# Two-layer graph network: masked attention, then graph convolution with residual normalisation

A Trainium2 kernel in raw Bass, and a series of changes to it. Each change is traced through the code, then its result is given.

The attention layer takes the adjacency matrix in 64 blocks of 128 rows and each block in 8 steps of 1024 columns, held in three slots of `logits`. The sync engine loads, Vector marks and masks, Pool scales by the scores, and the Scalar engine sums and exponentiates. The weights are split into fp16 high and low parts and turned by PE or by transposing DMAs into rings of four places, from which PE accumulates into `acc` in PSUM. The second layer prepares `support` and the largest entries of the first two adjacency blocks, then multiplies by the adjacency, adds the residual and normalises. Every engine runs the same periods with its own look-ahead constants, and counted semaphores order all of them.

## The inputs

The reference program's inputs, by name, type and shape:

~~~text
x: float32 [8192, 256]
adj: float32 [8192, 8192]
L0_gnn_H_v: float32 [256, 1]
L1_gnn_W: float32 [256, 256]
~~~

## The kernel

This version passes the check below. Parts that the changes do not touch are left out, as marked.

~~~python
from contextlib import ExitStack
import math
import concourse.bass as bass
from concourse import mybir
ALU = mybir.AluOpType
ACT = mybir.ActivationFunctionType
F32 = mybir.dt.float32
F16 = mybir.dt.float16
BF16 = mybir.dt.bfloat16
I32 = mybir.dt.int32
AX_X = mybir.AxisListType.X
P = 128
N = 8192
D = 256
NB = N // P
GROUP = 1024
TILES = GROUP // P
STEPS = N // GROUP
LOAD = 2048
LOADS = N // LOAD
SLOTS = 3
RING = 4
QUARTERS = 4
QUARTER = NB // QUARTERS
EPS = 1e-5
MASKED = -(2.0 ** 100)
EXP_SHIFT = 15.0 * math.log(2.0)
EARLY = 2
X_TOP = 2.0 ** 14
ROW = D + 4
def value(r, off):
    return SLOTS * r + off
def ahead(off, t, k, steps):
    more, k = divmod(k + steps, STEPS)
    return off + more, does(t, more), k
def does(t, lag):
    return t is None or 0 <= t + lag < NB
def graph_network(nc, x, adj, h_v, w, out):
    scores_row = nc.dram_tensor("scores_row", (NB, P), F32).ap()
    y_rows = nc.dram_tensor("y_rows", (N, ROW), F32).ap()
    x1_rows = nc.dram_tensor("x1_rows", (N, ROW), F32).ap()
    with ExitStack() as ctx:
        ident = ctx.enter_context(nc.sbuf_tensor("ident", [P, P], F32))
        least_sum = ctx.enter_context(nc.sbuf_tensor("least_sum", [P, 1], F32))
        attention_layer(nc, x, adj, h_v, scores_row, y_rows, ident, least_sum)
        convolution_layer(nc, adj, w, y_rows, x1_rows, out, ident, least_sum)
def attention_layer(nc, x, adj, h_v, scores_row, y_rows, ident, least_sum):
    MARK_AHEAD, SCALE_AHEAD, MASK_AHEAD, EXP_AHEAD, PARTS_AHEAD, DMA_AHEAD, PE_AHEAD = \
        17, 16, 15, 6, 4, 3, 2
    HIGH_BY_DVE = [7]
    LOW_BY_DVE = [3, 7]
    with ExitStack() as ctx:
        def sb(name, shape, dt):
            return ctx.enter_context(nc.sbuf_tensor(name, shape, dt))
        def sem(name):
            return ctx.enter_context(nc.semaphore(name))
        x_parts = sb("x_parts", [P, NB, 2, D], F16)
        scores = sb("scores", [P, N], F32)
        logits = sb("logits", [P, SLOTS, N], F32)
        absent = sb("absent", [P, 2, GROUP], BF16)
        unused = sb("unused", [P, GROUP], BF16)
        high = sb("high", [P, 2, GROUP], F16)
        wT_hi = sb("wT_hi", [P, RING, GROUP], F16)
        wT_lo = sb("wT_lo", [P, RING, GROUP], F16)
        y = sb("y", [P, SLOTS, ROW], F32)
        step_max = sb("step_max", [P, SLOTS, STEPS], F32)
        step_exp_sum = sb("step_exp_sum", [P, SLOTS, STEPS], F32)
        step_adj_sum = sb("step_adj_sum", [P, SLOTS, STEPS], F32)
        row_max = sb("row_max", [P, SLOTS], F32)
        exp_bias = sb("exp_bias", [P, SLOTS], F32)
        present = sb("present", [P, SLOTS], F32)
        adj_sum = sb("adj_sum", [P, SLOTS], F32)
        exp_sum = sb("exp_sum", [P, SLOTS], F32)
        exp_inv = sb("exp_inv", [P, SLOTS], F32)
        factor = sb("factor", [P, SLOTS], F32)
        carrier = sb("carrier", [P, 2], F32)
        stats = sb("stats", [P, 6], F32)
        mean_var = sb("mean_var", [P, 2], F32)
        x_all = logits[:, 1:3, :].rearrange("p a (t d) -> p (a t) d", d=D)
        early = wT_lo[:, :, :].rearrange("p a j -> p (a j)").bitcast(F32)
        h_row = early[:, 0:D]
        score_cols = early[:, D:D + NB]
# ... lines 83 to 88 left out
        turned = [ctx.enter_context(nc.psum_tensor(f"turned{i}", [P, GROUP], F32)) for i in range(2)]
        acc = [ctx.enter_context(nc.psum_tensor(f"acc{i}", [P, 2 * D], F32)) for i in range(SLOTS)]
# ... lines 91 to 131 left out
        tail = sem("tail")
        slots_free = sem("slots_free")
        y_ready = sem("y_ready")
        y_stored = sem("y_stored")
        y_free = sem("y_free")
        TAIL_STEPS = 7
        PAIRS = STEPS // 2
        HIGH_BY_ACT = [k for k in range(1, STEPS, 2) if k not in HIGH_BY_DVE]
        LOW_BY_POOL = [k for k in range(1, STEPS, 2) if k not in LOW_BY_DVE]
        def periods(eng, period):
            for t in (-3, -2, -1, 0):
                period(0, t, t)
            with eng.Fori(0, 20) as r:
                for off in (1, 2, 3):
                    period(r, off, None)
            for t in (61, 62, 63, 64):
                period(0, t, t)
        def static_below(r, g, n):
            return isinstance(r, int) and g < n
        def await_dma_turned(eng, r, off, k):
            eng.wait_ge(dma_turned[k % RING], 32 * (2 * value(r, off) + k // RING + 1))
        def low_place(off, k):
            return logits[:, off % SLOTS, k * GROUP:k * GROUP + GROUP // 2].bitcast(F16)
        def await_part(eng, by_dve, dve_steps, by_other, other_steps, r, off, k):
            ready, steps = (by_dve, dve_steps) if k in dve_steps else (by_other, other_steps)
            eng.wait_ge(ready, len(steps) * value(r, off) + steps.index(k) + 1)
        def make_high(eng, r, off, k):
            n = PAIRS * value(r, off) + k // 2
            if not static_below(r, n, 2):
                await_dma_turned(eng, r, off + (k - 4) // STEPS, (k - 4) % STEPS)
            eng.wait_ge(exp_done, STEPS * value(r, off) + k + 1)
            return (high[:, k // 2 % 2, :], logits[:, off % SLOTS, k * GROUP:(k + 1) * GROUP])
        def subtract_high(eng, r, off, k):
            await_part(eng, high_by_dve, HIGH_BY_DVE, high_by_act, HIGH_BY_ACT, r, off, k)
            return eng.tensor_tensor(low_place(off, k),
                                     logits[:, off % SLOTS, k * GROUP:(k + 1) * GROUP],
# ... lines 168 to 170 left out
        def _(sp):
            sp.sem_inc(y_free, SLOTS)
            def load(r, off, c):
                sp.dma_start(logits[:, off % SLOTS, c * LOAD:(c + 1) * LOAD],
                             adj[bass.ds(value(r, off) * P, P), c * LOAD:(c + 1) * LOAD]
                             ).then_inc(loaded[(off % SLOTS) * LOADS + c], 16)
            def prepare():
# ... lines 178 to 180 left out
                for q in range(QUARTERS):
                    rows = slice(q * QUARTER, (q + 1) * QUARTER)
                    sp.dma_start(x_all[:, rows, :], view[:, rows, :]).then_inc(x_in[q], 16)
                for c in range(LOADS):
                    load(0, 0, c)
# ... lines 186 to 197 left out
            def store(r, off):
                sp.wait_ge(y_ready, value(r, off) + 1)
                sp.sem_inc(carried, 1)
                sp.dma_start(y_rows[bass.ds(value(r, off) * P, P), :],
                             y[:, off % SLOTS, :]).then_inc(y_stored, 16)
            def turn(r, off, k):
                await_part(sp, low_by_dve, LOW_BY_DVE, low_by_pool, LOW_BY_POOL, r, off, k)
                sp.sem_inc(carried, 1)
                g = STEPS * value(r, off) + k
                if not static_below(r, g, RING):
                    sp.wait_ge(multiplied, g - RING + 1)
                    sp.sem_inc(carried, 1)
                for to, of in ((wT_hi, high[:, k // 2 % 2, :]), (wT_lo, low_place(off, k))):
                    sp.dma_start_transpose(to[:, k % RING, :].rearrange("p (t i) -> p t i", i=P), of
                                           ).then_inc(dma_turned[k % RING], 16)
            def period(r, off, t):
                if t == -3:
                    prepare()
                for k in range(STEPS):
                    o, there, kk = ahead(off, t, k, DMA_AHEAD)
                    if there and kk % 2 == 1:
                        turn(r, o, kk)
                    if k == 1 and does(t, 0):
                        sp.wait_ge(y_free, value(r, off) + 1)
                        sp.sem_inc(carried, 1)
                        sp.dma_start(y[:, off % SLOTS, 0:D], x[bass.ds(value(r, off) * P, P), :]
                                     ).then_inc(x_loaded[off % SLOTS], 16)
                    if k % 2 == 0 and does(t, 0) and does(t, SLOTS):
                        sp.wait_ge(pe_turned, PAIRS * value(r, off) + k // 2 + 1)
                        sp.sem_inc(carried, 1)
                        await_dma_turned(sp, r, off, k + 1)
                        sp.sem_inc(carried, 1)
                        load(r, off + SLOTS, k // 2)
                    if k == 7 and does(t, -1):
                        store(r, off - 1)
                if does(t, -1):
                    sp.wait_ge(y_stored, 16 * value(r, off))
                    sp.sem_inc(y_free, 1)
            periods(sp, period)
        @block.gpsimd
        def _(pool):
# ... lines 239 to 242 left out
            def period(r, off, t):
                for k in range(STEPS):
                    o, there, _ = ahead(off, t, k, SCALE_AHEAD)
                    if there:
                        part = logits[:, o % SLOTS, k * GROUP:(k + 1) * GROUP]
                        if t == -2 and k % 2 == 0:
                            pool.wait_ge(scores_in[k // 2], 16)
                        pool.wait_ge(marked, STEPS * value(r, o) + k + 1)
                        pool.wait_ge(adj_summed, STEPS * value(r, o) + k + 1)
                        pool.tensor_tensor(part, part, scores[:, k * GROUP:(k + 1) * GROUP],
                                           ALU.mult).then_inc(scaled, 1)
                    o, there, kk = ahead(off, t, k, PARTS_AHEAD)
                    if there and kk in LOW_BY_POOL:
                        subtract_high(pool, r, o, kk).then_inc(low_by_pool, 1)
            periods(pool, period)
        @block.scalar
        def _(act):
# ... lines 260 to 264 left out
            act.wait_ge(bound_ready, 1)
            act.activation(small[:, 2:3], small[:, 1:2], ACT.Sqrt).then_inc(rooted, 1)
            def x_high_part(q):
                rows = slice(q * QUARTER, (q + 1) * QUARTER)
                if q == 0:
                    act.wait_ge(gains_ready, 1)
                act.activation(x_parts[:, rows, 0, :], x_all[:, rows, :], ACT.Copy,
                               scale=gains[:, 0:1]).then_inc(x_high, 1)
            def sum_adj(r, off, k):
                u, g = off % SLOTS, STEPS * value(r, off) + k
                if k % 2 == 0:
                    act.wait_ge(loaded[u * LOADS + k // 2], 16 * (r + off // SLOTS + 1))
                if not static_below(r, g, 1):
                    act.wait_ge(adj_summed, g)
                act.activation(unused[:, :], logits[:, u, k * GROUP:(k + 1) * GROUP], ACT.Identity,
                               accum_out=step_adj_sum[:, u, k:k + 1]).then_inc(adj_summed, 1)
            def exponentiate(r, off, k):
                u = off % SLOTS
                part = logits[:, u, k * GROUP:(k + 1) * GROUP]
                if k == 0:
                    act.wait_ge(bias_ready, value(r, off) + 1)
                    act.wait_ge(slots_free, value(r, off) + 1)
                act.activation(part, part, ACT.Exp, bias=exp_bias[:, u:u + 1],
                               accum_out=step_exp_sum[:, u, k:k + 1]).then_inc(exp_done, 1)
            def high_from_psum(r, off, k):
                g = STEPS * value(r, off) + k
                act.wait_ge(pe_turned, PAIRS * value(r, off) + k // 2 + 1)
                if not static_below(r, g, RING):
                    act.wait_ge(multiplied, g - RING + 1)
                act.activation(wT_hi[:, k % RING, :], turned[k // 2 % 2][:, :],
                               ACT.Copy).then_inc(hi_ready, 1)
            def period(r, off, t):
                for k in range(STEPS):
                    o, there, kk = ahead(off, t, k, MARK_AHEAD)
                    if there:
                        sum_adj(r, o, kk)
                    if t == -2 and k % 2 == 1:
                        x_high_part(k // 2)
                    o, there, kk = ahead(off, t, k, PE_AHEAD)
                    if there and kk % 2 == 0:
                        high_from_psum(r, o, kk)
                    o, there, kk = ahead(off, t, k, PARTS_AHEAD)
                    if there and kk in HIGH_BY_ACT:
                        to, of = make_high(act, r, o, kk)
                        act.activation(to, of, ACT.Copy).then_inc(high_by_act, 1)
                    o, there, kk = ahead(off, t, k, EXP_AHEAD)
                    if there:
                        exponentiate(r, o, kk)
            periods(act, period)
        @block.vector
        def _(dve):
            dve.sem_inc(slots_free, SLOTS)
            dve.memset(least_sum[:, :], 3.0e38).then_inc(least_started, 1)
            dve.memset(ones, 1.0)
            links = [0]
            def then(ins):
                links[0] += 1
                ins.then_inc(chain, 1)
                dve.wait_ge(chain, links[0])
            dve.wait_ge(h_in, 16)
# ... lines 325 to 332 left out
            dve.wait_ge(squared, QUARTERS)
            dve.tensor_reduce(top[:, :], squares[:, :], AX_X, ALU.max).then_inc(topped, 1)
            dve.wait_ge(scores_turn, 1)
            dve.tensor_copy(score_rows, scores_turned[0:NB, 0:P]).then_inc(score_rows_ready, 1)
# ... lines 337 to 347 left out
            dve.wait_ge(gain_spread, 1)
            dve.tensor_copy(gains[:, :], spread).then_inc(gains_ready, 1)
            dve.wait_ge(gains_ready, 1)
            def x_low_part(q):
                dve.wait_ge(x_high, q + 1)
                rows = slice(q * QUARTER, (q + 1) * QUARTER)
                dve.scalar_tensor_tensor(out=x_parts[:, rows, 1, :], in0=x_all[:, rows, :],
                                         scalar=gains[:, 0:1], in1=x_parts[:, rows, 0, :],
                                         op0=ALU.mult, op1=ALU.subtract).then_inc(x_low, 1)
            def mark(r, off, k):
                u, g = off % SLOTS, STEPS * value(r, off) + k
                if k % 2 == 0:
                    dve.wait_ge(loaded[u * LOADS + k // 2], 16 * (r + off // SLOTS + 1))
                if not static_below(r, g, 2):
                    dve.wait_ge(masked, g - 1)
                dve.tensor_scalar(absent[:, k % 2, :], logits[:, u, k * GROUP:(k + 1) * GROUP],
                                  0.0, MASKED, ALU.is_equal, ALU.mult).then_inc(marked, 1)
            def mask(r, off, k):
                u, g = off % SLOTS, STEPS * value(r, off) + k
                part = logits[:, u, k * GROUP:(k + 1) * GROUP]
                dve.wait_ge(marked, g + 1)
                dve.wait_ge(scaled, g + 1)
                dve.memset(carrier[:, k % 2:k % 2 + 1], 0.0)
                dve.tensor_tensor_reduce(part, part, absent[:, k % 2, :], 1.0, 2 * MASKED,
                                         ALU.add, ALU.max,
                                         step_max[:, u, k:k + 1]).then_inc(masked, 1)
            def finish_max(r, off):
                u, b = off % SLOTS, value(r, off)
                dve.wait_ge(masked, STEPS * b + STEPS)
                dve.tensor_reduce(row_max[:, u:u + 1], step_max[:, u, :], AX_X,
                                  ALU.max).then_inc(max_found, 1)
                dve.wait_ge(adj_summed, STEPS * b + STEPS)
                dve.tensor_reduce(adj_sum[:, u:u + 1], step_adj_sum[:, u, :], AX_X, ALU.add)
                dve.wait_ge(max_found, b + 1)
                dve.tensor_scalar(present[:, u:u + 1], row_max[:, u:u + 1], MASKED / 2,
                                  gains[:, 1:2], ALU.is_gt, ALU.mult)
                dve.tensor_scalar(exp_bias[:, u:u + 1], row_max[:, u:u + 1], -1.0, EXP_SHIFT,
                                  ALU.mult, ALU.add).then_inc(bias_ready, 1)
            def low_from_psum(r, off, k):
                dve.wait_ge(hi_ready, PAIRS * value(r, off) + k // 2 + 1)
                dve.tensor_tensor(wT_lo[:, k % RING, :], turned[k // 2 % 2][:, :],
                                  wT_hi[:, k % RING, :], ALU.subtract).then_inc(lo_ready, 1)
            def finish_block(r, off):
                u, b = off % SLOTS, value(r, off)
                def follows(ins, n):
                    ins.then_inc(tail, 1)
                    dve.wait_ge(tail, TAIL_STEPS * b + n)
                dve.wait_ge(exp_done, STEPS * b + STEPS)
                dve.wait_ge(bias_ready, b + 1)
                follows(dve.tensor_reduce(exp_sum[:, u:u + 1], step_exp_sum[:, u, :], AX_X,
                                          ALU.add), 1)
                follows(dve.reciprocal(exp_inv[:, u:u + 1], exp_sum[:, u:u + 1]), 2)
                dve.wait_ge(x_loaded[u], 16 * (r + off // SLOTS + 1))
                dve.tensor_scalar(y[:, u, D:D + 1], adj_sum[:, u:u + 1], 1.0, None, ALU.add)
                dve.tensor_tensor(least_sum[:, :], least_sum[:, :], adj_sum[:, u:u + 1], ALU.min)
                follows(dve.tensor_tensor(factor[:, u:u + 1], exp_inv[:, u:u + 1],
                                          present[:, u:u + 1], ALU.mult), 3)
                dve.wait_ge(multiplied, STEPS * b + STEPS)
                follows(dve.scalar_tensor_tensor(out=y[:, u, 0:D], in0=acc[u][:, D:2 * D],
                                                 scalar=factor[:, u:u + 1], in1=y[:, u, 0:D],
                                                 op0=ALU.mult, op1=ALU.add), 4)
                follows(dve.scalar_tensor_tensor(out=y[:, u, 0:D], in0=acc[u][:, 0:D],
                                                 scalar=factor[:, u:u + 1], in1=y[:, u, 0:D],
                                                 op0=ALU.mult, op1=ALU.add), 5)
                follows(dve.bn_stats(stats[:, :], y[:, u, 0:D]), 6)
                dve.memset(y[:, u, D + 3:D + 4], 0.0)
                follows(dve.bn_aggr(mean_var[:, :], stats[:, :]), 7)
                dve.tensor_scalar(y[:, u, D + 1:D + 2], mean_var[:, 1:2], EPS, None, ALU.add)
                dve.tensor_copy(y[:, u, D + 2:D + 3], mean_var[:, 0:1]).then_inc(y_ready, 1)
                dve.sem_inc(slots_free, 1)
            def period(r, off, t):
                for k in range(STEPS):
                    o, there, kk = ahead(off, t, k, MASK_AHEAD)
                    if there:
                        mask(r, o, kk)
                        if kk == STEPS - 1:
                            finish_max(r, o)
                    o, there, kk = ahead(off, t, k, MARK_AHEAD)
                    if there:
                        mark(r, o, kk)
                    if t == -2 and k % 2 == 1:
                        x_low_part(k // 2)
                    o, there, kk = ahead(off, t, k, PE_AHEAD)
                    if there and kk % 2 == 0:
                        low_from_psum(r, o, kk)
                    o, there, kk = ahead(off, t, k, PARTS_AHEAD)
                    if there and kk in HIGH_BY_DVE:
                        to, of = make_high(dve, r, o, kk)
                        dve.tensor_copy(to, of).then_inc(high_by_dve, 1)
                    if there and kk in LOW_BY_DVE:
                        subtract_high(dve, r, o, kk).then_inc(low_by_dve, 1)
                    if k == 4 and does(t, -1):
                        finish_block(r, off - 1)
            periods(dve, period)
        @block.tensor
        def _(pe):
            pe.wait_ge(ident_ready, 1)
            pe.wait_ge(scored, NB)
            pe.transpose(scores_turned[0:NB, 0:P], score_cols, ident[:, :]
# ... lines 447 to 452 left out
            def turn(r, off, k):
                m = PAIRS * value(r, off) + k // 2
                pe.wait_ge(exp_done, STEPS * value(r, off) + k + 1)
                if not static_below(r, m, 2):
                    pe.wait_ge(lo_ready, m - 1)
# ... lines 458 to 462 left out
            def period(r, off, t):
                if does(t, 0):
                    if t == 0:
                        pe.wait_ge(x_low, QUARTERS)
                    pe.wait_ge(slots_free, value(r, off) + 1)
                for k in range(STEPS):
                    o, there, kk = ahead(off, t, k, PE_AHEAD)
                    if there and kk % 2 == 0:
                        turn(r, o, kk)
                    if not does(t, 0):
                        continue
                    if k % 2 == 0:
                        pe.wait_ge(lo_ready, PAIRS * value(r, off) + k // 2 + 1)
                    else:
                        await_dma_turned(pe, r, off, k)
                    for i in range(TILES):
                        j = k * TILES + i
                        tile = slice(i * P, (i + 1) * P)
                        pe.matmul(acc[off % SLOTS][:, :], wT_hi[:, k % RING, tile],
                                  x_parts[:, j, :, :].rearrange("p a d -> p (a d)"),
                                  start=(j == 0), stop=(j == NB - 1), skip_group_check=True)
                        mm = pe.matmul(acc[off % SLOTS][:, D:2 * D], wT_lo[:, k % RING, tile],
                                       x_parts[:, j, 0, :], start=False, stop=(j == NB - 1),
                                       skip_group_check=True)
                    mm.then_inc(multiplied, 1)
            periods(pe, period)
def convolution_layer(nc, adj, w, y_rows, x1_rows, out, ident, least_sum):
    with ExitStack() as ctx:
        def sb(name, shape, dt):
            return ctx.enter_context(nc.sbuf_tensor(name, shape, dt))
        support = sb("support", [P, NB, 2, D], F16)
        rows = sb("rows", [P, SLOTS, N], F32)
        step_top = sb("step_top", [P, SLOTS, STEPS], F32)
        prepare_support(nc, adj, w, y_rows, x1_rows, ident, least_sum, support, rows, step_top)
        aggregate(nc, adj, x1_rows, out, ident, support, rows, step_top)
def prepare_support(nc, adj, w, y_rows, x1_rows, ident, least_sum, support, rows, step_top):
    BUFS = 4
    PAIR = 2
    PAIRS = NB // PAIR
    LOOPS = 5
    LAST = 3 + LOOPS * BUFS
    LATE = LOOPS * GROUP
    with ExitStack() as ctx:
        def sb(name, shape, dt):
            return ctx.enter_context(nc.sbuf_tensor(name, shape, dt))
        def sem(name):
            return ctx.enter_context(nc.semaphore(name))
# ... lines 510 to 523 left out
        w_turned = ctx.enter_context(nc.psum_tensor("w_turned", [P, 2 * D], F32))
        extremes_turned = ctx.enter_context(nc.psum_tensor("extremes_turned", [P, 512], F32))
        spread = extremes_turned[:, 2 * P:2 * P + 2]
        turned = [ctx.enter_context(nc.psum_tensor(f"x1_turned{i}", [P, PAIR * D], F32))
                  for i in range(2)]
        product = [ctx.enter_context(nc.psum_tensor(f"product{i}", [P, PAIR * D], F32))
# ... lines 530 to 555 left out
        def periods(eng, period, before={}):
            for t in (-3, -2, -1, 0, 1, 2):
                if t in before:
                    before[t]()
                period(0, t, t)
            with eng.Fori(0, LOOPS) as r:
                for off in (3, 4, 5, 6):
                    period(r, off, None)
            for t in range(LAST, PAIRS + 1):
                period(0, t, t)
# ... lines 566 to 569 left out
        def await_x1_place(eng, r, off, t):
            if t is None or t + 2 >= BUFS:
# ... lines 572 to 574 left out
                eng.wait_ge(support_lo, done)
        def support_part(m, a, part):
            return support[:, bass.ds(m * PAIR + a, 1), part, :].rearrange("p a d -> p (a d)")
        block = ctx.enter_context(nc.Block())
        @block.sync
        def _(sp):
            sp.dma_start(w_in[:, :, :], w.rearrange("(a p) d -> p a d", p=P)).then_inc(w_loaded, 16)
            def load(r, off):
                sp.dma_start(y[:, off % BUFS, :, :], pair_of(y_rows, BUFS * r + off)
                             ).then_inc(loaded[off % BUFS], 16)
            def period(r, off, t):
                m = BUFS * r + off
                if t == -3:
                    for b in range(BUFS):
                        load(0, b)
                if has(t, 2):
                    u = (off + 2) % BUFS
                    sp.wait_ge(x1_by_dve, m + 3)
                    sp.wait_ge(x1_by_act, m + 3)
                    if has(t, 2 + BUFS):
                        load(r, off + 2 + BUFS)
                    sp.wait_ge(factors_ready, m + 3)
                    sp.dma_start(pair_of(x1_rows, m + 2), x1[:, u, :, :]
                                 ).then_inc(x1_stored[u], 16)
                if t is None and off - 3 < EARLY:
                    i = off - 3
                    sp.dma_start(rows[:, i, bass.ds(r * GROUP, GROUP)],
                                 adj[i * P:(i + 1) * P, bass.ds(r * GROUP, GROUP)]
                                 ).then_inc(fetched[i], 16)
                if t in (LAST, LAST + 3):
                    i = (t - LAST) // 3
                    sp.dma_start(rows[:, i, LATE:], adj[i * P:(i + 1) * P, LATE:]
                                 ).then_inc(fetched[i], 16)
            periods(sp, period)
            for i in range(BUFS):
                sp.wait_ge(x1_stored[i], 16 * (PAIRS // BUFS))
        @block.scalar
        def _(act):
            def root_of_bound():
                act.wait_ge(bound_squared, 1)
                act.activation(small[:, 3:4], small[:, 2:3], ACT.Sqrt).then_inc(bound_ready, 1)
            def period(r, off, t):
                m = BUFS * r + off
# ... lines 618 to 647 left out
        def _(dve):
            links = [0]
            def follows(ins):
                links[0] += 1
                ins.then_inc(chain, 1)
                dve.wait_ge(chain, links[0])
# ... lines 654 to 689 left out
            def make_factors(u):
                dve.tensor_scalar(x1[:, u, :, D:D + 1], dinv[:, u, :, 0:1], gains[:, 0:1], None,
                                  ALU.mult)
                dve.tensor_scalar(x1[:, u, :, D + 1:D + 2], dinv[:, u, :, 0:1], gains[:, 1:2], None,
                                  ALU.mult).then_inc(factors_ready, 1)
            def period(r, off, t):
                m = BUFS * r + off
                if has(t, 3):
                    u = (off + 3) % BUFS
                    dve.wait_ge(rooted, m + 4)
                    if t is None or t + 3 >= BUFS:
                        dve.wait_ge(factors_ready, m + 3 - BUFS + 1)
                        dve.wait_ge(x1_by_act, m + 3 - BUFS + 1)
                    dve.reciprocal(dinv[:, u, :, :], root[:, u, :, :]).then_inc(inverted, 1)
                if has(t, 2):
                    u = (off + 2) % BUFS
# ... lines 706 to 719 left out
                if has(t, -1):
                    dve.wait_ge(support_hi, m)
                    for a in range(PAIR):
                        ins = dve.scalar_tensor_tensor(
# ... lines 724 to 726 left out
                            in1=support_part(m - 1, a, 0), op0=ALU.mult, op1=ALU.subtract)
                    ins.then_inc(support_lo, 1)
                if t is None and off - 5 in range(EARLY):
                    i = off - 5
                    dve.wait_ge(fetched[i], 16 * (r + 1))
                    dve.tensor_reduce(step_top[:, i, bass.ds(r, 1)],
                                      rows[:, i, bass.ds(r * GROUP, GROUP)],
                                      AX_X, ALU.max, apply_absolute_value=True)
                if t is not None and t >= LAST + 2 and t - (LAST + 2) < EARLY * (STEPS - LOOPS):
                    i, k = divmod(t - (LAST + 2), STEPS - LOOPS)
                    k += LOOPS
                    dve.wait_ge(fetched[i], 16 * (LOOPS + 1))
                    dve.tensor_reduce(step_top[:, i, k:k + 1],
                                      rows[:, i, k * GROUP:(k + 1) * GROUP],
                                      AX_X, ALU.max, apply_absolute_value=True)
            periods(dve, period, {0: find_gain})
        @block.tensor
        def _(pe):
            pe.wait_ge(w_loaded, 16)
            for k in range(2):
                for i in range(2):
                    mm = pe.transpose(w_turned[:, k * D + i * P:k * D + (i + 1) * P],
                                      w_in[:, i, k * P:(k + 1) * P], ident[:, :])
# ... lines 750 to 753 left out
                    mm = pe.transpose(extremes_turned[0:1, i * P:(i + 1) * P], extremes[:, i:i + 1],
                                      ident[:, :])
                mm.then_inc(extremes_turn, 1)
                pe.wait_ge(w_ready, 1)
            def spread_gains():
                pe.wait_ge(gain_pair, 1)
                pe.matmul(spread, ones[:, :], small[:, 6:8], start=True, stop=True
                          ).then_inc(gain_spread, 1)
            def period(r, off, t):
                m = BUFS * r + off
                if has(t, 1):
                    pe.wait_ge(x1_by_dve, m + 2)
                    pe.wait_ge(x1_by_act, m + 2)
# ... lines 767 to 787 left out
def aggregate(nc, adj, x1_rows, out, ident, support, rows, step_top):
    BY_PE = {2: 0, 4: 1, 7: 0}
    PE_ORDER = sorted(BY_PE)
    BY_DMA = [k for k in range(STEPS) if k not in BY_PE]
    PARTS_AHEAD, DMA_AHEAD, PE_AHEAD = 4, 3, 2
    with ExitStack() as ctx:
        def sb(name, shape, dt):
            return ctx.enter_context(nc.sbuf_tensor(name, shape, dt))
        def sem(name):
            return ctx.enter_context(nc.semaphore(name))
# ... lines 798 to 816 left out
        turned = [ctx.enter_context(nc.psum_tensor(f"a_turned{i}", [P, 2 * GROUP], F16)) for i in range(2)]
        acc = [ctx.enter_context(nc.psum_tensor(f"a_acc{i}", [P, 2 * D], F32)) for i in range(SLOTS)]
# ... lines 819 to 839 left out
        TAIL_STEPS = 6
        SCALING_STEPS = 4
        def periods(eng, period):
            for t in (-1, 0):
                period(0, t, t)
            with eng.Fori(0, 20) as r:
                for off in (1, 2, 3):
                    period(r, off, None)
            for t in (61, 62, 63, 64):
                period(0, t, t)
# ... lines 850 to 860 left out
            def load(r, off, c):
                sp.dma_start(rows[:, off % SLOTS, c * LOAD:(c + 1) * LOAD],
                             adj[bass.ds(value(r, off) * P, P), c * LOAD:(c + 1) * LOAD]
                             ).then_inc(loaded[(off % SLOTS) * LOADS + c], 16)
# ... lines 865 to 875 left out
            def period(r, off, t):
                if does(t, 0):
                    sp.wait_ge(slots_free, value(r, off) + 1)
                    sp.dma_start(x1[:, off % SLOTS, :], x1_rows[bass.ds(value(r, off) * P, P), :]
                                 ).then_inc(x1_loaded[off % SLOTS], 16)
                for k in range(STEPS):
                    o, there, kk = ahead(off, t, k, DMA_AHEAD)
                    if there and kk in BY_DMA:
                        turn(r, o, kk)
                    if t == -1 and k >= STEPS - LOADS:
                        for b in range(EARLY, SLOTS):
                            load(0, b, k - (STEPS - LOADS))
                    if k % 2 == 1 and does(t, 0) and does(t, SLOTS):
                        sp.wait_ge(lo_ready, STEPS * value(r, off) + k + 1)
                        load(r, off + SLOTS, k // 2)
                    if k == 5 and does(t, -1):
                        b = value(r, off - 1)
                        sp.wait_ge(tail, TAIL_STEPS * b + TAIL_STEPS)
                        sp.dma_start(out[bass.ds(b * P, P), :], result[:, (off - 1) % SLOTS, :]
                                     ).then_inc(stored, 16)
                if does(t, -1):
                    sp.wait_ge(stored, 16 * value(r, off))
                    sp.sem_inc(result_free, 1)
# ... lines 899 to 917 left out
            def period(r, off, t):
                for k in range(STEPS):
                    o, there, kk = ahead(off, t, k, PARTS_AHEAD)
                    if there:
                        high_part(r, o, kk)
                    o, there, kk = ahead(off, t, k, PE_AHEAD)
                    if there and kk in BY_PE:
                        evacuate(r, o, kk)
                    if does(t, -1) and k == 3:
                        u, b = (off - 1) % SLOTS, value(r, off - 1)
                        act.wait_ge(totalled, b + 1)
                        act.wait_ge(x1_loaded[u], 16 * (r + (off - 1) // SLOTS + 1))
                        act.activation(message[:, u, :], total[:, :], ACT.Relu,
                                       scale=x1[:, u, D + 1:D + 2]).then_inc(message_ready, 1)
                    if does(t, -1) and k == 4:
                        act.wait_ge(varied, value(r, off - 1) + 1)
                        act.activation(root[:, :], mean_var[:, 1:2], ACT.Sqrt,
                                       bias=eps[:, 0:1]).then_inc(rooted, 1)
            periods(act, period)
        @block.vector
        def _(dve):
# ... lines 939 to 948 left out
            def find_scale(r, off):
                u, b = off % SLOTS, value(r, off)
                def follows(ins, n):
                    ins.then_inc(scaling, 1)
                    dve.wait_ge(scaling, SCALING_STEPS * b + n)
                if not (isinstance(r, int) and b < EARLY):
                    dve.wait_ge(topped, STEPS * (b - EARLY + 1))
                follows(dve.tensor_reduce(top[:, u, 0:1], step_top[:, u, :], AX_X, ALU.max), 1)
                follows(dve.tensor_scalar(top[:, u, 0:1], top[:, u, 0:1], 2.0 ** -100, None,
                                          ALU.max), 2)
                follows(dve.tensor_scalar(top[:, u, 1:2].bitcast(I32), top[:, u, 0:1].bitcast(I32),
                                          0x7F800000, None, ALU.bitwise_and), 3)
                follows(dve.reciprocal(top[:, u, 2:3], top[:, u, 1:2]), 4)
                dve.tensor_scalar(inv_scale[:, u:u + 1], top[:, u, 1:2], 1.0 / X_TOP, None, ALU.mult)
                dve.tensor_scalar(scale[:, u:u + 1], top[:, u, 2:3], X_TOP, None,
                                  ALU.mult).then_inc(scale_ready, 1)
            def low_part(r, off, k):
# ... lines 966 to 968 left out
                dve.scalar_tensor_tensor(out=parts[:, k % RING, 1, :],
                                         in0=rows[:, u, k * GROUP:(k + 1) * GROUP],
                                         scalar=scale[:, u:u + 1], in1=parts[:, k % RING, 0, :],
                                         op0=ALU.mult, op1=ALU.subtract).then_inc(lo_ready, 1)
            def add_parts(r, off):
                u, b = off % SLOTS, value(r, off)
                hi = support[:, bass.ds(b, 1), 0, :].rearrange("p a d -> p (a d)")
                lo = support[:, bass.ds(b, 1), 1, :].rearrange("p a d -> p (a d)")
                dve.tensor_tensor(own[:, :], hi, lo, ALU.add).then_inc(tail, 1)
                dve.wait_ge(multiplied, STEPS * b + STEPS)
                dve.wait_ge(tail, TAIL_STEPS * b + 1)
                dve.scalar_tensor_tensor(out=total_lo[:, :], in0=acc[u][:, D:2 * D],
                                         scalar=inv_scale[:, u:u + 1], in1=own[:, :],
                                         op0=ALU.mult, op1=ALU.add).then_inc(tail, 1)
                dve.wait_ge(tail, TAIL_STEPS * b + 2)
                dve.scalar_tensor_tensor(out=total[:, :], in0=acc[u][:, 0:D],
                                         scalar=inv_scale[:, u:u + 1], in1=total_lo[:, :],
                                         op0=ALU.mult, op1=ALU.add).then_inc(totalled, 1)
            def add_residual(r, off):
                u, b = off % SLOTS, value(r, off)
                dve.wait_ge(message_ready, b + 1)
                dve.tensor_tensor(y[:, :], message[:, u, :], x1[:, u, 0:D],
                                  ALU.add).then_inc(tail, 1)
                dve.wait_ge(tail, TAIL_STEPS * b + 3)
                dve.bn_stats(stats[:, :], y[:, :]).then_inc(tail, 1)
                dve.wait_ge(tail, TAIL_STEPS * b + 4)
                dve.memset(carrier[:, :], 0.0)
                dve.bn_aggr(mean_var[:, :], stats[:, :]).then_inc(varied, 1)
            def normalise(r, off):
                u, b = off % SLOTS, value(r, off)
                dve.wait_ge(rooted, b + 1)
                dve.reciprocal(rstd[:, :], root[:, :]).then_inc(tail, 1)
                dve.wait_ge(tail, TAIL_STEPS * b + 5)
                dve.wait_ge(result_free, b + 1)
                dve.tensor_scalar(result[:, u, :], y[:, :], mean_var[:, 0:1], rstd[:, 0:1],
                                  ALU.subtract, ALU.mult).then_inc(tail, 1)
                dve.sem_inc(slots_free, 1)
            def period(r, off, t):
                if t == -1:
                    find_scale(0, 0)
                for k in range(STEPS):
                    o, there, kk = ahead(off, t, k, PARTS_AHEAD)
                    if there:
                        low_part(r, o, kk)
                    if does(t, 2) and t != -1:
                        find_top(r, off + 2, k)
                    if does(t, -1):
                        if k == 2:
                            add_parts(r, off - 1)
                        if k == 3:
                            add_residual(r, off - 1)
                        if k == 4:
                            normalise(r, off - 1)
                if does(t, 2):
                    find_scale(r, off + 2)
            periods(dve, period)
        @block.tensor
        def _(pe):
            pe.wait_ge(ident16_ready, 1)
            def turn(r, off, k):
# ... lines 1029 to 1044 left out
            def period(r, off, t):
                if does(t, 0):
                    pe.wait_ge(slots_free, value(r, off) + 1)
                for k in range(STEPS):
                    o, there, kk = ahead(off, t, k, PE_AHEAD)
                    if there and kk in BY_PE:
                        turn(r, o, kk)
                    if not does(t, 0):
                        continue
                    turned_by(r, off, k)
                    for i in range(TILES):
                        j = k * TILES + i
                        tile = slice(i * P, (i + 1) * P)
                        pe.matmul(acc[off % SLOTS][:, :], aT[:, k % RING, 0, tile],
                                  support[:, j, :, :].rearrange("p a d -> p (a d)"),
                                  start=(j == 0), stop=(j == NB - 1), skip_group_check=True)
                        mm = pe.matmul(acc[off % SLOTS][:, D:2 * D], aT[:, k % RING, 1, tile],
                                       support[:, j, 0, :], start=False, stop=(j == NB - 1),
                                       skip_group_check=True)
                    mm.then_inc(multiplied, 1)
            periods(pe, period)
def kernel(**inputs):
# ... lines 1067 to 1071 left out
    for name in ("x", "adj", "L0_gnn_H_v", "L1_gnn_W"):
        a = np.ascontiguousarray(inputs[name])
        arrays[f"in_{name}"] = a
        args.append(nc.dram_tensor(f"in_{name}", a.shape, mybir.dt.from_np(a.dtype),
                                   kind="ExternalInput").ap())
    out = nc.dram_tensor("out_0", (N, D), F32, kind="ExternalOutput").ap()
# ... lines 1078 to 1081 left out
~~~

## The check

Each version is built for the chip and then run in the instruction-level simulator with its race detector on. The run must end, and the outputs must be finite and agree with the reference within bounds. A version can fail by a data race (a PSUM bank conflict among them), a semaphore race, a deadlock, NaN or inf, wrong values, a read of memory that it has not written, or a refusal by the build. The simulator fills memory that was never written with NaN and refuses most reads of bytes that still belong to an earlier tile.

## Change 1, to the kernel above

~~~diff
--- before.py
+++ after.py
@@ -45,8 +45,9 @@
         attention_layer(nc, x, adj, h_v, scores_row, y_rows, ident, least_sum)
         convolution_layer(nc, adj, w, y_rows, x1_rows, out, ident, least_sum)
 def attention_layer(nc, x, adj, h_v, scores_row, y_rows, ident, least_sum):
-    MARK_AHEAD, SCALE_AHEAD, MASK_AHEAD, EXP_AHEAD, PARTS_AHEAD, DMA_AHEAD, PE_AHEAD = \
-        17, 16, 15, 6, 4, 3, 2
+    MARK_AHEAD, SUM_AHEAD, SCALE_AHEAD, MASK_AHEAD = 18, 17, 16, 15
+    EXP_AHEAD, PARTS_AHEAD, DMA_AHEAD, PE_AHEAD = 6, 4, 3, 2
+    MARKS = 3
     HIGH_BY_DVE = [7]
     LOW_BY_DVE = [3, 7]
     with ExitStack() as ctx:
@@ -57,8 +58,7 @@
         x_parts = sb("x_parts", [P, NB, 2, D], F16)
         scores = sb("scores", [P, N], F32)
         logits = sb("logits", [P, SLOTS, N], F32)
-        absent = sb("absent", [P, 2, GROUP], BF16)
-        unused = sb("unused", [P, GROUP], BF16)
+        absent = sb("absent", [P, MARKS, GROUP], BF16)
         high = sb("high", [P, 2, GROUP], F16)
         wT_hi = sb("wT_hi", [P, RING, GROUP], F16)
         wT_lo = sb("wT_lo", [P, RING, GROUP], F16)
@@ -150,6 +150,8 @@
             return isinstance(r, int) and g < n
         def await_dma_turned(eng, r, off, k):
             eng.wait_ge(dma_turned[k % RING], 32 * (2 * value(r, off) + k // RING + 1))
+        def mark_place(off, k):
+            return (off * STEPS + k) % MARKS
         def low_place(off, k):
             return logits[:, off % SLOTS, k * GROUP:k * GROUP + GROUP // 2].bitcast(F16)
         def await_part(eng, by_dve, dve_steps, by_other, other_steps, r, off, k):
@@ -227,6 +229,8 @@
                         sp.sem_inc(carried, 1)
                         await_dma_turned(sp, r, off, k + 1)
                         sp.sem_inc(carried, 1)
+                        sp.wait_ge(adj_summed, STEPS * value(r, off) + k + SUM_AHEAD + 1)
+                        sp.sem_inc(carried, 1)
                         load(r, off + SLOTS, k // 2)
                     if k == 7 and does(t, -1):
                         store(r, off - 1)
@@ -270,13 +274,19 @@
                     act.wait_ge(gains_ready, 1)
                 act.activation(x_parts[:, rows, 0, :], x_all[:, rows, :], ACT.Copy,
                                scale=gains[:, 0:1]).then_inc(x_high, 1)
-            def sum_adj(r, off, k):
+            def unused_place(r, off, t, k):
+                o, there, kk = ahead(off, t, k, 2 - (k + 1) % 2)
+                if not there:
+                    return wT_hi[:, RING - 1, :].bitcast(BF16)
+                await_part(act, low_by_dve, LOW_BY_DVE, low_by_pool, LOW_BY_POOL, r, o, kk)
+                return logits[:, o % SLOTS, kk * GROUP + GROUP // 2:(kk + 1) * GROUP].bitcast(BF16)
+            def sum_adj(r, off, k, unused):
                 u, g = off % SLOTS, STEPS * value(r, off) + k
                 if k % 2 == 0:
                     act.wait_ge(loaded[u * LOADS + k // 2], 16 * (r + off // SLOTS + 1))
                 if not static_below(r, g, 1):
                     act.wait_ge(adj_summed, g)
-                act.activation(unused[:, :], logits[:, u, k * GROUP:(k + 1) * GROUP], ACT.Identity,
+                act.activation(unused, logits[:, u, k * GROUP:(k + 1) * GROUP], ACT.Identity,
                                accum_out=step_adj_sum[:, u, k:k + 1]).then_inc(adj_summed, 1)
             def exponentiate(r, off, k):
                 u = off % SLOTS
@@ -295,9 +305,9 @@
                                ACT.Copy).then_inc(hi_ready, 1)
             def period(r, off, t):
                 for k in range(STEPS):
-                    o, there, kk = ahead(off, t, k, MARK_AHEAD)
+                    o, there, kk = ahead(off, t, k, SUM_AHEAD)
                     if there:
-                        sum_adj(r, o, kk)
+                        sum_adj(r, o, kk, unused_place(r, off, t, k))
                     if t == -2 and k % 2 == 1:
                         x_high_part(k // 2)
                     o, there, kk = ahead(off, t, k, PE_AHEAD)
@@ -358,9 +368,9 @@
                 u, g = off % SLOTS, STEPS * value(r, off) + k
                 if k % 2 == 0:
                     dve.wait_ge(loaded[u * LOADS + k // 2], 16 * (r + off // SLOTS + 1))
-                if not static_below(r, g, 2):
-                    dve.wait_ge(masked, g - 1)
-                dve.tensor_scalar(absent[:, k % 2, :], logits[:, u, k * GROUP:(k + 1) * GROUP],
+                if not static_below(r, g, MARKS):
+                    dve.wait_ge(masked, g - MARKS + 1)
+                dve.tensor_scalar(absent[:, mark_place(off, k), :], logits[:, u, k * GROUP:(k + 1) * GROUP],
                                   0.0, MASKED, ALU.is_equal, ALU.mult).then_inc(marked, 1)
             def mask(r, off, k):
                 u, g = off % SLOTS, STEPS * value(r, off) + k
@@ -368,7 +378,7 @@
                 dve.wait_ge(marked, g + 1)
                 dve.wait_ge(scaled, g + 1)
                 dve.memset(carrier[:, k % 2:k % 2 + 1], 0.0)
-                dve.tensor_tensor_reduce(part, part, absent[:, k % 2, :], 1.0, 2 * MASKED,
+                dve.tensor_tensor_reduce(part, part, absent[:, mark_place(off, k), :], 1.0, 2 * MASKED,
                                          ALU.add, ALU.max,
                                          step_max[:, u, k:k + 1]).then_inc(masked, 1)
             def finish_max(r, off):
~~~

The change marks one step further ahead with three `absent` places, and sends the discarded output of `sum_adj` to consumed halves of `logits` instead of `unused`. Two things are to be checked: whether each `carrier` column is rewritten in `mask` only after its previous `memset` is known to be complete, through the last block, and whether every place from `unused_place` has no pending reader or writer.

`mask` of step g clears column `k % 2` of `carrier`, so it rewrites the column of step g - 2. `mask(g)` is now followed by `mark(g + 3)`, which waits for `masked` g + 1, and this orders the memsets while marks last. Steps run to 511; the last mark follows `mask` of 508 and waits for 509. Step 511 rewrites column 1 of step 509, which needs `masked` 510. Its own `marked` 512 comes from the mark issued just ahead of step 509's memset, and `scaled` 512 from Pool work behind that mark. `hi_ready` and `high_by_act` reach only block 62, and through them Vector learns of no mask later than 506. The two writes of `carrier` are unordered: a data race, though both store 0.0 and a chip would keep the same bytes.

`unused_place` awaits `low_by_dve` or `low_by_pool` of an odd step, then gives its upper half; `low_place` is the lower half. `adj_summed` orders successive sums and the next `load`. The early fallback, `wT_hi` place 3, is next written by `turn` of step 3, behind a `high_by_act` that follows those sums. This place holds.

Verdict: it fails with a data race.

Result: the version failed with a data race.

~~~text
RaceCondition: Single-core race (core 0)
WRITE(carrier) without proper synchronization with prior op WRITE(carrier) which is DVE instruction #3601, but this WRITE is only synchronized with DVE instructions through #3600.
Prior Instruction I-2473 : DVE Memset wait:S[scaled]>=510 out=[dt.float32@carrier_set+1:[[2, 128], [1, 1]]] mode=Const constant=0 
Current Instruction I-2485 : DVE Memset wait:S[scaled]>=512 out=[dt.float32@carrier_set+1:[[2, 128], [1, 1]]] mode=Const constant=0 
~~~

## Change 2, to the kernel above

This one passes the check and is taken as given; a later change starts from it.

~~~diff
--- before.py
+++ after.py
@@ -45,8 +45,9 @@
         attention_layer(nc, x, adj, h_v, scores_row, y_rows, ident, least_sum)
         convolution_layer(nc, adj, w, y_rows, x1_rows, out, ident, least_sum)
 def attention_layer(nc, x, adj, h_v, scores_row, y_rows, ident, least_sum):
-    MARK_AHEAD, SCALE_AHEAD, MASK_AHEAD, EXP_AHEAD, PARTS_AHEAD, DMA_AHEAD, PE_AHEAD = \
-        17, 16, 15, 6, 4, 3, 2
+    MARK_AHEAD, SUM_AHEAD, SCALE_AHEAD, MASK_AHEAD = 18, 17, 16, 15
+    EXP_AHEAD, PARTS_AHEAD, DMA_AHEAD, PE_AHEAD = 6, 4, 3, 2
+    MARKS = 3
     HIGH_BY_DVE = [7]
     LOW_BY_DVE = [3, 7]
     with ExitStack() as ctx:
@@ -57,8 +58,7 @@
         x_parts = sb("x_parts", [P, NB, 2, D], F16)
         scores = sb("scores", [P, N], F32)
         logits = sb("logits", [P, SLOTS, N], F32)
-        absent = sb("absent", [P, 2, GROUP], BF16)
-        unused = sb("unused", [P, GROUP], BF16)
+        absent = sb("absent", [P, MARKS, GROUP], BF16)
         high = sb("high", [P, 2, GROUP], F16)
         wT_hi = sb("wT_hi", [P, RING, GROUP], F16)
         wT_lo = sb("wT_lo", [P, RING, GROUP], F16)
@@ -73,7 +73,7 @@
         exp_sum = sb("exp_sum", [P, SLOTS], F32)
         exp_inv = sb("exp_inv", [P, SLOTS], F32)
         factor = sb("factor", [P, SLOTS], F32)
-        carrier = sb("carrier", [P, 2], F32)
+        carrier = sb("carrier", [P, STEPS], F32)
         stats = sb("stats", [P, 6], F32)
         mean_var = sb("mean_var", [P, 2], F32)
         x_all = logits[:, 1:3, :].rearrange("p a (t d) -> p (a t) d", d=D)
@@ -150,6 +150,8 @@
             return isinstance(r, int) and g < n
         def await_dma_turned(eng, r, off, k):
             eng.wait_ge(dma_turned[k % RING], 32 * (2 * value(r, off) + k // RING + 1))
+        def mark_place(off, k):
+            return (off * STEPS + k) % MARKS
         def low_place(off, k):
             return logits[:, off % SLOTS, k * GROUP:k * GROUP + GROUP // 2].bitcast(F16)
         def await_part(eng, by_dve, dve_steps, by_other, other_steps, r, off, k):
@@ -227,6 +229,8 @@
                         sp.sem_inc(carried, 1)
                         await_dma_turned(sp, r, off, k + 1)
                         sp.sem_inc(carried, 1)
+                        sp.wait_ge(adj_summed, STEPS * value(r, off) + k + SUM_AHEAD + 1)
+                        sp.sem_inc(carried, 1)
                         load(r, off + SLOTS, k // 2)
                     if k == 7 and does(t, -1):
                         store(r, off - 1)
@@ -270,7 +274,13 @@
                     act.wait_ge(gains_ready, 1)
                 act.activation(x_parts[:, rows, 0, :], x_all[:, rows, :], ACT.Copy,
                                scale=gains[:, 0:1]).then_inc(x_high, 1)
-            def sum_adj(r, off, k):
+            def unused_place(r, off, t, k):
+                o, there, kk = ahead(off, t, k, 2 - (k + 1) % 2)
+                if not there:
+                    return wT_hi[:, RING - 1, :].bitcast(BF16)
+                await_part(act, low_by_dve, LOW_BY_DVE, low_by_pool, LOW_BY_POOL, r, o, kk)
+                return logits[:, o % SLOTS, kk * GROUP + GROUP // 2:(kk + 1) * GROUP].bitcast(BF16)
+            def sum_adj(r, off, k, unused):
                 u, g = off % SLOTS, STEPS * value(r, off) + k
                 if k % 2 == 0:
                     act.wait_ge(loaded[u * LOADS + k // 2], 16 * (r + off // SLOTS + 1))
@@ -295,9 +305,9 @@
                                ACT.Copy).then_inc(hi_ready, 1)
             def period(r, off, t):
                 for k in range(STEPS):
-                    o, there, kk = ahead(off, t, k, MARK_AHEAD)
+                    o, there, kk = ahead(off, t, k, SUM_AHEAD)
                     if there:
-                        sum_adj(r, o, kk)
+                        sum_adj(r, o, kk, unused_place(r, off, t, k))
                     if t == -2 and k % 2 == 1:
                         x_high_part(k // 2)
                     o, there, kk = ahead(off, t, k, PE_AHEAD)
@@ -358,17 +368,17 @@
                 u, g = off % SLOTS, STEPS * value(r, off) + k
                 if k % 2 == 0:
                     dve.wait_ge(loaded[u * LOADS + k // 2], 16 * (r + off // SLOTS + 1))
-                if not static_below(r, g, 2):
-                    dve.wait_ge(masked, g - 1)
-                dve.tensor_scalar(absent[:, k % 2, :], logits[:, u, k * GROUP:(k + 1) * GROUP],
+                if not static_below(r, g, MARKS):
+                    dve.wait_ge(masked, g - MARKS + 1)
+                dve.tensor_scalar(absent[:, mark_place(off, k), :], logits[:, u, k * GROUP:(k + 1) * GROUP],
                                   0.0, MASKED, ALU.is_equal, ALU.mult).then_inc(marked, 1)
             def mask(r, off, k):
                 u, g = off % SLOTS, STEPS * value(r, off) + k
                 part = logits[:, u, k * GROUP:(k + 1) * GROUP]
                 dve.wait_ge(marked, g + 1)
                 dve.wait_ge(scaled, g + 1)
-                dve.memset(carrier[:, k % 2:k % 2 + 1], 0.0)
-                dve.tensor_tensor_reduce(part, part, absent[:, k % 2, :], 1.0, 2 * MASKED,
+                dve.memset(carrier[:, k:k + 1], 0.0)
+                dve.tensor_tensor_reduce(part, part, absent[:, mark_place(off, k), :], 1.0, 2 * MASKED,
                                          ALU.add, ALU.max,
                                          step_max[:, u, k:k + 1]).then_inc(masked, 1)
             def finish_max(r, off):
~~~

## Change 3, on top of change 2

This one passes the check and is taken as given; some later changes start from it.

~~~diff
--- before.py
+++ after.py
@@ -286,7 +286,7 @@
                     act.wait_ge(loaded[u * LOADS + k // 2], 16 * (r + off // SLOTS + 1))
                 if not static_below(r, g, 1):
                     act.wait_ge(adj_summed, g)
-                act.activation(unused[:, :], logits[:, u, k * GROUP:(k + 1) * GROUP], ACT.Identity,
+                act.activation(unused, logits[:, u, k * GROUP:(k + 1) * GROUP], ACT.Identity,
                                accum_out=step_adj_sum[:, u, k:k + 1]).then_inc(adj_summed, 1)
             def exponentiate(r, off, k):
                 u = off % SLOTS
~~~

## Change 4, on top of change 3

~~~diff
--- before.py
+++ after.py
@@ -74,6 +74,7 @@
         exp_inv = sb("exp_inv", [P, SLOTS], F32)
         factor = sb("factor", [P, SLOTS], F32)
         carrier = sb("carrier", [P, STEPS], F32)
+        tail_carrier = sb("tail_carrier", [P, 1], F32)
         stats = sb("stats", [P, 6], F32)
         mean_var = sb("mean_var", [P, 2], F32)
         x_all = logits[:, 1:3, :].rearrange("p a (t d) -> p (a t) d", d=D)
@@ -135,6 +136,7 @@
         y_stored = sem("y_stored")
         y_free = sem("y_free")
         TAIL_STEPS = 7
+        TAIL_FROM = 2
         PAIRS = STEPS // 2
         HIGH_BY_ACT = [k for k in range(1, STEPS, 2) if k not in HIGH_BY_DVE]
         LOW_BY_POOL = [k for k in range(1, STEPS, 2) if k not in LOW_BY_DVE]
@@ -397,34 +399,43 @@
                 dve.wait_ge(hi_ready, PAIRS * value(r, off) + k // 2 + 1)
                 dve.tensor_tensor(wT_lo[:, k % RING, :], turned[k // 2 % 2][:, :],
                                   wT_hi[:, k % RING, :], ALU.subtract).then_inc(lo_ready, 1)
-            def finish_block(r, off):
+            def finish_block(r, off, n):
                 u, b = off % SLOTS, value(r, off)
-                def follows(ins, n):
-                    ins.then_inc(tail, 1)
+                if n:
                     dve.wait_ge(tail, TAIL_STEPS * b + n)
-                dve.wait_ge(exp_done, STEPS * b + STEPS)
-                dve.wait_ge(bias_ready, b + 1)
-                follows(dve.tensor_reduce(exp_sum[:, u:u + 1], step_exp_sum[:, u, :], AX_X,
-                                          ALU.add), 1)
-                follows(dve.reciprocal(exp_inv[:, u:u + 1], exp_sum[:, u:u + 1]), 2)
-                dve.wait_ge(x_loaded[u], 16 * (r + off // SLOTS + 1))
-                dve.tensor_scalar(y[:, u, D:D + 1], adj_sum[:, u:u + 1], 1.0, None, ALU.add)
-                dve.tensor_tensor(least_sum[:, :], least_sum[:, :], adj_sum[:, u:u + 1], ALU.min)
-                follows(dve.tensor_tensor(factor[:, u:u + 1], exp_inv[:, u:u + 1],
-                                          present[:, u:u + 1], ALU.mult), 3)
-                dve.wait_ge(multiplied, STEPS * b + STEPS)
-                follows(dve.scalar_tensor_tensor(out=y[:, u, 0:D], in0=acc[u][:, D:2 * D],
-                                                 scalar=factor[:, u:u + 1], in1=y[:, u, 0:D],
-                                                 op0=ALU.mult, op1=ALU.add), 4)
-                follows(dve.scalar_tensor_tensor(out=y[:, u, 0:D], in0=acc[u][:, 0:D],
-                                                 scalar=factor[:, u:u + 1], in1=y[:, u, 0:D],
-                                                 op0=ALU.mult, op1=ALU.add), 5)
-                follows(dve.bn_stats(stats[:, :], y[:, u, 0:D]), 6)
-                dve.memset(y[:, u, D + 3:D + 4], 0.0)
-                follows(dve.bn_aggr(mean_var[:, :], stats[:, :]), 7)
-                dve.tensor_scalar(y[:, u, D + 1:D + 2], mean_var[:, 1:2], EPS, None, ALU.add)
-                dve.tensor_copy(y[:, u, D + 2:D + 3], mean_var[:, 0:1]).then_inc(y_ready, 1)
-                dve.sem_inc(slots_free, 1)
+                if n == 0:
+                    dve.wait_ge(exp_done, STEPS * b + STEPS)
+                    dve.wait_ge(bias_ready, b + 1)
+                    dve.tensor_reduce(exp_sum[:, u:u + 1], step_exp_sum[:, u, :], AX_X,
+                                      ALU.add).then_inc(tail, 1)
+                elif n == 1:
+                    dve.reciprocal(exp_inv[:, u:u + 1], exp_sum[:, u:u + 1]).then_inc(tail, 1)
+                    dve.wait_ge(x_loaded[u], 16 * (r + off // SLOTS + 1))
+                    dve.tensor_scalar(y[:, u, D:D + 1], adj_sum[:, u:u + 1], 1.0, None, ALU.add)
+                    dve.tensor_tensor(least_sum[:, :], least_sum[:, :], adj_sum[:, u:u + 1],
+                                      ALU.min)
+                elif n == 2:
+                    dve.tensor_tensor(factor[:, u:u + 1], exp_inv[:, u:u + 1],
+                                      present[:, u:u + 1], ALU.mult).then_inc(tail, 1)
+                elif n == 3:
+                    dve.wait_ge(multiplied, STEPS * b + STEPS)
+                    dve.scalar_tensor_tensor(out=y[:, u, 0:D], in0=acc[u][:, D:2 * D],
+                                             scalar=factor[:, u:u + 1], in1=y[:, u, 0:D],
+                                             op0=ALU.mult, op1=ALU.add).then_inc(tail, 1)
+                elif n == 4:
+                    dve.scalar_tensor_tensor(out=y[:, u, 0:D], in0=acc[u][:, 0:D],
+                                             scalar=factor[:, u:u + 1], in1=y[:, u, 0:D],
+                                             op0=ALU.mult, op1=ALU.add).then_inc(tail, 1)
+                elif n == 5:
+                    dve.bn_stats(stats[:, :], y[:, u, 0:D]).then_inc(tail, 1)
+                    dve.memset(y[:, u, D + 3:D + 4], 0.0)
+                elif n == 6:
+                    dve.memset(tail_carrier[:, :], 0.0)
+                    dve.bn_aggr(mean_var[:, :], stats[:, :]).then_inc(tail, 1)
+                else:
+                    dve.tensor_scalar(y[:, u, D + 1:D + 2], mean_var[:, 1:2], EPS, None, ALU.add)
+                    dve.tensor_copy(y[:, u, D + 2:D + 3], mean_var[:, 0:1]).then_inc(y_ready, 1)
+                    dve.sem_inc(slots_free, 1)
             def period(r, off, t):
                 for k in range(STEPS):
                     o, there, kk = ahead(off, t, k, MASK_AHEAD)
@@ -432,6 +443,8 @@
                         mask(r, o, kk)
                         if kk == STEPS - 1:
                             finish_max(r, o)
+                    if TAIL_FROM <= k < TAIL_FROM + 4 and does(t, -1):
+                        finish_block(r, off - 1, 2 * (k - TAIL_FROM))
                     o, there, kk = ahead(off, t, k, MARK_AHEAD)
                     if there:
                         mark(r, o, kk)
@@ -444,10 +457,10 @@
                     if there and kk in HIGH_BY_DVE:
                         to, of = make_high(dve, r, o, kk)
                         dve.tensor_copy(to, of).then_inc(high_by_dve, 1)
+                    if TAIL_FROM <= k < TAIL_FROM + 4 and does(t, -1):
+                        finish_block(r, off - 1, 2 * (k - TAIL_FROM) + 1)
                     if there and kk in LOW_BY_DVE:
                         subtract_high(dve, r, o, kk).then_inc(low_by_dve, 1)
-                    if k == 4 and does(t, -1):
-                        finish_block(r, off - 1)
             periods(dve, period)
         @block.tensor
         def _(pe):
~~~

The change cuts `finish_block` into eight pieces spread over steps 2 to 5 of a period, and adds `tail_carrier`. Two things are to be checked: whether the wait on `multiplied` at its new step needs nothing that the vector engine issues later, and whether each piece's wait on `tail` covers every earlier result that it reads or overwrites.

Piece 3 holds `dve.wait_ge(multiplied, STEPS * b + STEPS)` and stands at `k` 3 of period b + 1, which is Vector step 8b + 11. The count 8b + 8 is PE's last step of block b. PE needs the transposes of step 7, issued after `low_by_dve` from Vector step 8b + 3 (`PARTS_AHEAD` 4), and `lo_ready` of step 6 from 8b + 4 (`PE_AHEAD` 2). On the way PE turns step 0 of block b + 1, whose exponential needs `bias_ready` from `finish_max` at Vector step 8b. All are issued before 8b + 11, so the wait closes no circle.

Pieces 0 to 6 raise `tail` once each, 7 per block, and piece n waits for 7b + n, the increment of piece n - 1. Thus `exp_sum`, `exp_inv`, `factor`, both updates of `y`, `stats` and `mean_var` are each complete before the next piece uses them. Piece 0 waits for `exp_done` and `bias_ready`. The former `tail_carrier` memset stands ahead of the `bn_aggr` counted at 7b, which the previous block's piece 7 awaited. `slots_free` rises after 7b + 7, with both reads of `acc[u]` done.

Verdict: it passes the check.

Result: the version passed the check.

## Change 5, on top of change 3

~~~diff
--- before.py
+++ after.py
@@ -229,8 +229,6 @@
                         sp.sem_inc(carried, 1)
                         await_dma_turned(sp, r, off, k + 1)
                         sp.sem_inc(carried, 1)
-                        sp.wait_ge(adj_summed, STEPS * value(r, off) + k + SUM_AHEAD + 1)
-                        sp.sem_inc(carried, 1)
                         load(r, off + SLOTS, k // 2)
                     if k == 7 and does(t, -1):
                         store(r, off - 1)
~~~

The change removes the sync engine's wait on `adj_summed`, with the `carried` increment after it, before `load(r, off + SLOTS, k // 2)`. Two things are to be checked: whether the remaining waits order the load after every `sum_adj` write to the halves of `logits` that it refills, and whether no wait depends on the number of increments of `carried`.

At `t == 0`, `k` 0 the sync engine issues `load(r, off + SLOTS, k // 2)` for block 3: slot 0, columns 0 to 2047. Its remaining waits are `pe_turned` 1 and `dma_turned[1]` 32; earlier in that step `turn` of step 3 awaited `low_by_dve` 1. That chain reaches ACT through `high_by_act` 2, the high part of step 3, which ACT issues at `t == -1`, `k` 7 behind sum 16.

At its own `t == 0`, `k` 0 ACT issues sum 17. `unused_place` looks 1 step ahead, to step 1 of block 0, and awaits only `low_by_pool` 1. The discarded output goes to slot 0, columns 1536 to 2047, inside the loaded range. Sum 17 stands behind everything the load has waited for, so the two writes of `logits` are unordered, a data race. If the load lands first, the sum overwrites adjacency of block 3, on a chip too.

`carried` occurs in the printed lines only in `sp.sem_inc(carried, 1)`; a load now makes two such increments instead of three. The load's condition does not compare it, so the fault is the missing order on `adj_summed`.

Verdict: it fails with a data race.

Result: the version failed with a data race.

~~~text
RaceCondition: Single-core race (core 0)
WRITE(logits) without proper synchronization with prior op WRITE(logits) which is Activation instruction #36, but this WRITE is only synchronized with Activation instructions through #34. The current op is SDMA packets on HWDGE queue of SP (qSPDynamicHW) engines 0,1,2,3,4,5,6,7,8,9,10,11,12,13,14,15 (#26 on engine 0).
Prior Instruction I-960 : ACT Activation wait:S[adj_summed]>=17 out=[dt.bfloat16@logits_set+3072:[[49152, 128], [1, 1024]], dt.float32@step_adj_sum_set+17:[[24, 128], [1, 1]]] in=[dt.float32@logits_set+17408:[[24576, 128], [1, 1024]], 0, 1, 0] func=ActivationFunctionType.Identity  update:S[adj_summed]++1
[cut]
~~~

## Change 6, to the kernel above

~~~diff
--- before.py
+++ after.py
@@ -1005,7 +1005,8 @@
                 dve.sem_inc(slots_free, 1)
             def period(r, off, t):
                 if t == -1:
-                    find_scale(0, 0)
+                    for b in range(EARLY):
+                        find_scale(0, b)
                 for k in range(STEPS):
                     o, there, kk = ahead(off, t, k, PARTS_AHEAD)
                     if there:
@@ -1019,7 +1020,7 @@
                             add_residual(r, off - 1)
                         if k == 4:
                             normalise(r, off - 1)
-                if does(t, 2):
+                if does(t, 2) and t != -1:
                     find_scale(r, off + 2)
             periods(dve, period)
         @block.tensor
~~~

The change runs `find_scale` for all `EARLY` blocks at the start of period `t == -1` and skips the call at that period's end. Two things are to be checked: whether `find_scale` runs exactly once per block in order, keeping the counts of `scaling` and `scale_ready`, and whether `step_top` for both early blocks is complete when they are read.

`EARLY` is 2, so period -1 opens with `find_scale(0, 0)` and `find_scale(0, 1)`. The call at its end had `off + 2` = 1, and `t != -1` drops just that one. `t == 0` gives block 2, the 20 trips of three give 3 to 62, `t == 61` gives 63, and `does(62, 2)` is false: 64 blocks, once each, ascending. `scaling` rises by 4 per call; block 0 waits for 1 to 4, block 1 for 5 to 8, and `scale_ready` reaches 2. Both calls skip `topped`, neither waits on another engine, and they write different slots of `top`, `scale` and `inv_scale`.

In `prepare_support`, Vector reduces columns 0 to 4 of `step_top` in the loop and 5 to 7 at `t` 25 to 27 for block 0 and 28 to 30 for block 1, each behind a wait on `fetched`. Block 0's are followed by three more reductions, and `find_scale(0, 0)` reads them at the place where the kernel above, which passes, already reads them. Block 1's row is read after waits for `scaling` up to 4, raised by instructions queued behind those reductions. Both rows are complete.

Verdict: it passes the check.

Result: the version passed the check.
